# Chunked delta-rule attention block with output projection and gated FFN

A Trainium2 kernel in raw Bass, and a series of changes to it. Each change is traced through the code, then its result is given.

The kernel walks 16 spans of 256 tokens for two batches, two spans per loop trip, with hand-placed semaphores whose targets `since(per_span, n)` grow with the span. Dense matmul jobs rotate over four PSUM tensors `D` by `job % 4`, and tiled 32×32 matmuls rotate over `T`. In each span two sets of 32-row triangular systems are solved in `t_prob`: the vector queue takes the columns below `SPLIT`, GpSimd takes the rest, and on the vector queue set 1 trails set 0 by `LEAD` steps. The solved sets are transposed into `tt`, which shares the buffer `mt` with `m_prob`, and the tensor queue reads `tt` for the W and U groups. Between solve steps the vector queue also adds the output projection and runs `fuse_tile`, which fills the four-slot ring `fuse` that `high_part` and `low_part` split into `f_hi` and `f_lo`.

## The inputs

The reference program's inputs, by name, type and shape:

~~~text
L0_attn_hidden_states: float32 [2, 4096, 512]
L0_attn_Wq: float32 [512, 512]
L0_attn_Wk: float32 [512, 512]
L0_attn_Wv: float32 [512, 512]
L0_attn_Wb: float32 [512, 16]
L0_attn_o_norm_weight: float32 [32]
L0_attn_Wo: float32 [512, 512]
L0_ffn_gate_w: float32 [512, 1536]
L0_ffn_up_w: float32 [512, 1536]
L0_ffn_down_w: float32 [1536, 512]
L0_ffn_gate_scale: float32 [1536]
L0_ffn_up_scale: float32 [1536]
L0_ffn_down_scale: float32 [512]
~~~

## The kernel

This version passes the check below. Parts that the changes do not touch are left out, as marked.

~~~python
import concourse.bass as bass
from concourse import mybir
from contextlib import ExitStack
BATCH, LENGTH, DM = 2, 4096, 512
HEADS, DH = 16, 32
INNER = 1536
P = 128
SPAN_B = 256
SPANS = LENGTH // SPAN_B
TOK = BATCH * SPAN_B
TILES = TOK // P
CHUNK = 32
STEPS = SPAN_B // CHUNK
BC = BATCH * STEPS
QUADS = P // DH
MS = HEADS // QUADS
KT_ = DM // P
IC = INNER // P
LN_EPS = O_EPS = 1e-05
JOB_K, JOB_V, JOB_B, JOB_Q, JOB_WO, JOB_DN = 0, 4, 8, 9, 21, 41
PROJECTIONS = 13
XT_BANKS = [1, 2, 3, 1]
DENSE, XT_FIRST = 49, 4
DONE_XT = 44
TILED = 32
DONE_UW, DONE_CHAIN = 8, 16
V_STEPS, P_STEPS = 160, 100
FUSE_RING = 4
SPLIT = 11
LOW_FIRST = 4
LOW_AT = {18: 1, 30: 2}
LEAD = 15
OUT_AT = {17: 0, 19: 1, 21: 2, 24: 3}
FUSE_AT = {15: 3, 25: 4, 28: 5, 31: 6, 34: 7}
W_AT = {35: 0, 38: 1, 41: 2}
NEWTONS = 3
def gate_up_job(half):
    return 13 + half if half < 8 else 17 + half
def done_dense(job):
    return job if job < JOB_DN + 3 else DENSE - 1
def delta_block_kernel(nc: bass.Bass, x: bass.AP, wq: bass.AP, wk: bass.AP, wv: bass.AP, wb: bass.AP,
                       onw: bass.AP, wo: bass.AP, gate_w: bass.AP, up_w: bass.AP, down_w: bass.AP,
                       gate_s: bass.AP, up_s: bass.AP, down_s: bass.AP, out: bass.AP):
    F32, F16, BF16, I32 = mybir.dt.float32, mybir.dt.float16, mybir.dt.bfloat16, mybir.dt.int32
    ALU = mybir.AluOpType
    ACT = mybir.ActivationFunctionType
    AX = mybir.AxisListType.X
    x_v = x.rearrange("b (i h p) d -> b i p h d", h=2, p=P)
    out_v = out.rearrange("b (i h p) d -> b i p h d", h=2, p=P)
    ctx = ExitStack()
    with ctx:
        def sb(name, shape, dt=F32):
            return ctx.enter_context(nc.sbuf_tensor(name, shape, dt))
        def sem(name):
            return ctx.enter_context(nc.semaphore(name))
        w_hi = sb("w_hi", [P, KT_, 3 * DM + P], F16)
        w_lo = sb("w_lo", [P, KT_, 3 * DM + P], F16)
        wo_hi = sb("wo_hi", [P, MS, DM], F16)
        wo_lo = sb("wo_lo", [P, MS, DM], F16)
        wgu = sb("wgu", [P, KT_, 2 * INNER], F16)
        wd = sb("wd", [P, IC, DM], BF16)
        xs = sb("xs", [P, 2, TILES, DM])
        xt_hi = sb("xt_hi", [P, KT_, TOK], F16)
        xt_lo = sb("xt_lo", [P, KT_, TOK], F16)
        f_hi = sb("f_hi", [P, IC, TOK], F16)
        f_lo = sb("f_lo", [P, IC, TOK], F16)
        sg = sb("sg", [P, 2, TOK])
        fuse = sb("fuse", [P, FUSE_RING, TOK])
        kpv = sb("kpv", [P, 3, MS * BC * DH])
        qt = sb("qt", [P, MS * BC, DH])
        kq = sb("kq", [P, MS * BC, 2, CHUNK])
        at = sb("at", [P, 2048])
        mt = sb("mt", [P, 2048])
        outer_v = sb("outer_v", [P, 512])
        outer_p = sb("outer_p", [P, 256])
        state = sb("state", [P, BATCH, MS, DH])
        bt = sb("bt", [P, BC, CHUNK])
        tb = sb("tb", [P, MS, BC])
        beta = sb("beta", [P, MS * BC])
        ssk, ssq, sso = (sb(n, [P, MS * BC]) for n in ("ssk", "ssq", "sso"))
        rk, ro, newton = (sb(n, [P, MS * BC]) for n in ("rk", "ro", "newton"))
        q_scale = sb("q_scale", [P, 1])
        stats = sb("stats", [P, TILES, 6])
        mv = sb("mv", [P, TILES, 2])
        var_e = sb("var_e", [P, TILES])
        rstd = sb("rstd", [P, TILES])
        ident = sb("ident", [P, P])
        causal = sb("causal", [P, CHUNK])
        ones = sb("ones", [P, 1])
        neg_half = sb("neg_half", [P, MS * BC])
        pos_half = sb("pos_half", [P, IC])
        gs = sb("gs", [P, IC])
        us = sb("us", [P, IC])
        usf = sb("usf", [P, IC])
        row_inv = sb("row_inv", [P, IC])
        row_fs = sb("row_fs", [P, IC])
        bound = sb("bound", [P, 2 * IC])
        b_a = sb("b_a", [P, IC])
        b_b = sb("b_b", [P, IC])
        ds_row = sb("ds_row", [P, DM])
        onw4 = sb("onw4", [P, 1])
        wb_raw = sb("wb_raw", [P, KT_, HEADS])
        amax = sb("amax", [P, 5])
        amax_all = sb("amax_all", [P, 5])
        amax_e = sb("amax_e", [P, 5])
        w_scale = sb("w_scale", [P, 5])
        w_inv = sb("w_inv", [P, 5])
        D = [ctx.enter_context(nc.psum_tensor(f"D{b}", [P, 512], F32)) for b in range(4)]
        T = [ctx.enter_context(nc.psum_tensor(f"T{b}", [P, 512], F32)) for b in range(4)]
        kt, pt, vt = (kpv[:, i, :].rearrange("p (n d) -> p n d", d=DH) for i in range(3))
        t_flat = qt[:, :, :].rearrange("p n d -> p (n d)")
        a_nat = at[:, :].rearrange("p (g n s) -> p g n s", g=2, n=32)
        t_prob = t_flat.rearrange("p (g i c) -> p g i c", g=2, i=CHUNK)
        m_prob = mt[:, :].rearrange("p (g j i) -> p g j i", g=2, j=CHUNK)
        tt = mt[:, :].rearrange("p (n t) -> p n t", t=CHUNK)
        xn = at[:, :].rearrange("p (j d) -> p j d", j=TILES)
        o_hi, o_lo = f_hi[:, IC - MS:, :], f_lo[:, IC - MS:, :]
        kq_flat = kq[:, :, :, :].rearrange("p n a t -> p (n a t)")
        o_t = kq_flat[:, 0:2048].rearrange("p (m n) -> p m n", m=MS)
        o_tok = kq_flat[:, 2048:4096]
        u_v = vt[:, :, :].rearrange("p (m b c) d -> p b c m d", m=MS, b=BATCH)
        ot_v = qt[:, :, :].rearrange("p (m b c) t -> p b c m t", m=MS, b=BATCH)
        sq_acc = f_hi[:, :, :].rearrange("p a b -> p (a b)").bitcast(F32)
        raw = [kq_flat[:, 0:INNER], kq_flat[:, INNER:2 * INNER]]
        magic = [at[:, 0:INNER], mt[:, 0:INNER]]
        vt_flat = vt[:, :, :].rearrange("p n d -> p (n d)")
        dense_done, tiled_done = sem("dense_done"), sem("tiled_done")
        x_loaded, y_stored = sem("x_loaded"), sem("y_stored")
        w_loaded = [sem(f"w_loaded{n}") for n in range(5)]
        small_loaded = sem("small_loaded")
        stage_loaded = [sem(f"stage_loaded{n}") for n in range(2)]
        wd_ready = sem("wd_ready")
        consts = sem("consts")
        amax_ready, amax_summed, scales_ready = sem("amax_ready"), sem("amax_summed"), sem("scales_ready")
        hi_ready, proj_ready = sem("hi_ready"), sem("proj_ready")
        wgu_ready, sq_ready, sq_added = sem("wgu_ready"), sem("sq_ready"), sem("sq_added")
        norms_full, bound2_ready, bound_ready, ffn_ready = (
            sem("norms_full"), sem("bound2_ready"), sem("bound_ready"), sem("ffn_ready"))
        set_v = sem("set_v")
        var_ready, rstd_ready, xn_ready = sem("var_ready"), sem("rstd_ready"), sem("xn_ready")
# ... lines 141 to 143 left out
        ssk_ready, rk_ready, kq_ready = sem("ssk_ready"), sem("rk_ready"), sem("kq_ready")
        m_ready, zero_ready, diag_ready, t_ready = sem("m_ready"), sem("zero_ready"), sem("diag_ready"), sem("t_ready")
        tt_ready, p_ready = sem("tt_ready"), sem("p_ready")
        u_ready, w_ready, r_ready, s_ready = sem("u_ready"), sem("w_ready"), sem("r_ready"), sem("s_ready")
        ws_read, qs_ready, otok_ready = sem("ws_read"), sem("qs_ready"), sem("otok_ready")
        sg_ready, f_ready, fhi_ready, flo_ready = sem("sg_ready"), sem("f_ready"), sem("fhi_ready"), sem("flo_ready")
# ... lines 150 to 153 left out
        def at_span(it, par, per_span, n=0):
            return it * (2 * per_span) + (par * per_span + n)
# ... lines 156 to 184 left out
            def load_x(span, par):
                for b in range(BATCH):
                    sp.dma_start(xs[:, par, 2 * b:2 * b + 2, :], x_v[b, span]).then_inc(x_loaded, 16)
            def store_y(span, par):
                for b in range(BATCH):
                    sp.dma_start(out_v[b, span], xs[:, par, 2 * b:2 * b + 2, :]).then_inc(y_stored, 16)
# ... lines 191 to 209 left out
        def _(pe):
            def quads(out, lhs, rhs, start=True, stop=True):
                for h in range(QUADS):
                    s = slice(32 * h, 32 * h + 32)
                    last = nc.tensor.matmul(out[s], lhs[s], rhs[s], start=start, stop=stop)
                return last
            def transpose_xn(j, bank):
                for k in range(KT_):
                    last = nc.tensor.transpose(D[bank][:, k * P:(k + 1) * P], xn[:, j, k * P:(k + 1) * P], ident[:, :])
                last.then_inc(dense_done, 1)
            def project_out(j, bank):
                n = 0
                for m in range(MS):
                    for o_part, w in ((o_hi, wo_hi), (o_lo, wo_hi), (o_hi, wo_lo)):
                        last = nc.tensor.matmul(D[bank][:, :], o_part[:, m, j * P:(j + 1) * P], w[:, m, :],
                                                start=n == 0, stop=n == 3 * MS - 1)
                        n += 1
                last.then_inc(dense_done, 1)
# ... lines 228 to 240 left out
            def two_spans(it):
                for par in range(2):
                    def since(per_span, n=0):
                        return at_span(it, par, per_span, n)
# ... lines 245 to 274 left out
                    def gate_up(half):
                        bank = take(gate_up_job(half))
                        ic, side = divmod(half, 2)
                        c = side * INNER + ic * P
                        for k in range(KT_):
                            nc.tensor.matmul(D[bank][:, :], wgu[:, k, c:c + P], xt_hi[:, k, :], start=k == 0, stop=False)
                            last = nc.tensor.matmul(D[bank][:, :], wgu[:, k, c:c + P], xt_lo[:, k, :],
                                                    start=False, stop=k == KT_ - 1)
                        last.then_inc(dense_done, 1)
                    def gram(g):
                        pe.wait_ge(kq_ready, since(MS, g // 2 + 1))
                        if g < 4:
                            pe.wait_ge(qs_ready if g < 2 else o_ready, since(STEPS))
                        else:
                            pe.wait_ge(p_ready, since(8, g - 3))
                        pe.nop(nofuse=True)
                        for n in range(8):
                            both = kq_flat.rearrange("p (n t) -> p n t", t=2 * CHUNK)[:, 8 * g + n, :]
                            last = quads(T[g % 4][:, 64 * n:64 * n + 64], both[:, 0:CHUNK], both)
                        last.then_inc(tiled_done, 1)
                    for g in range(8):
                        gram(g)
# ... lines 297 to 303 left out
                    for g in range(8):
# ... lines 305 to 307 left out
                        for n in range(8):
                            pc = 8 * g + n
                            last = quads(T[g % 4][:, 64 * n:64 * n + 64], tt[:, pc, :], kpv[:, 0:3:2, pc * DH:(pc + 1) * DH])
                        last.then_inc(tiled_done, 1)
                        gate_up(16 + g)
                    def down(j, part):
                        bank = (JOB_DN + j) % 4
                        if j == 0:
                            pe.wait_ge(flo_ready, since(IC, 3 * part + 3))
                        for ic in range(3 * part, 3 * part + 3):
                            nc.tensor.matmul(D[bank][:, :], f_hi[:, ic, j * P:(j + 1) * P], wd[:, ic, :], start=ic == 0, stop=False)
                            last = nc.tensor.matmul(D[bank][:, :], f_lo[:, ic, j * P:(j + 1) * P], wd[:, ic, :],
                                                    start=False, stop=ic == IC - 1)
                        if part == 3:
                            last.then_inc(dense_done, 1)
                    for c in range(STEPS):
                        if c == 0:
                            pe.wait_ge(w_ready, since(8, 8))
                        pe.wait_ge(s_ready, since(STEPS, c))
                        pe.wait_ge(*((qs_ready, since(STEPS, c - 1)) if c >= 2 else (u_ready, since(8, 8))))
                        pe.nop(nofuse=True)
                        for b in range(BATCH):
                            for m in range(MS):
                                n, pc = b * MS + m, m * BC + b * STEPS + c
                                last = quads(T[c % 2][:, 64 * n:64 * n + 64], state[:, b, m, :],
                                             kq_flat[:, 64 * pc:64 * pc + 64])
                        last.then_inc(tiled_done, 1)
                        if c % 2 == 0:
                            take(JOB_DN + c // 2)
# ... lines 337 to 341 left out
                        for b in range(BATCH):
                            for m in range(MS):
                                n, pc = b * MS + m, m * BC + b * STEPS + c
                                last = quads(T[2 + c % 2][:, 64 * n:64 * n + 64], vt[:, pc, :],
                                             kpv[:, 0:2, pc * DH:(pc + 1) * DH])
                        last.then_inc(tiled_done, 1)
                        down(c // 2, 2 * (c % 2) + 1)
                        if c == STEPS - 2:
# ... lines 350 to 362 left out
        def _(act):
            def evacuate_xt(j, bank):
                nc.scalar.activation(xt_hi[:, :, j * P:(j + 1) * P], D[bank][:, :].rearrange("p (k n) -> p k n", k=KT_),
                                     ACT.Copy).then_inc(xt_hi_ready, 1)
# ... lines 367 to 385 left out
            def o_squares(it, par):
                act.wait_ge(otok_ready, at_span(it, par, 1, 1))
                nc.scalar.activation(flat(pt), o_tok, ACT.Square, scale=q_scale[:, :]).then_inc(o_sq, 1)
            def o_high(it, par):
                act.wait_ge(ot_ready, at_span(it, par, 1, 1))
                nc.scalar.activation(o_hi, o_t, ACT.Copy).then_inc(ohi_ready, 1)
            def two_spans(it):
                for par in range(2):
                    def since(per_span, n=0):
                        return at_span(it, par, per_span, n)
                    def full(job):
                        act.wait_ge(dense_done, since(DENSE, XT_FIRST + done_dense(job) + 1))
                        return job % 4
# ... lines 399 to 411 left out
                    def high_part(ic):
                        act.wait_ge(f_ready, since(IC, ic + 1))
                        nc.scalar.activation(f_hi[:, ic, :], fuse[:, ic % FUSE_RING, :], ACT.Copy).then_inc(fhi_ready, 1)
                    def silu_gate(ic):
                        bank = full(gate_up_job(2 * ic))
                        nc.scalar.activation(sg[:, ic % 2, :], D[bank][:, :], ACT.Silu,
                                             scale=gs[:, ic:ic + 1]).then_inc(sg_ready, 1)
                        if ic % 8:
                            high_part(ic - 1)
                    def copy_u(g):
                        act.wait_ge(w_ready, since(8, g + 1))
                        nc.scalar.activation(vt[:, 8 * g:8 * g + 8, :],
                                             T[g % 4][:, :].rearrange("p (n a d) -> p n a d", n=8, a=2)[:, :, 1, :],
                                             ACT.Copy).then_inc(u_ready, 1)
# ... lines 426 to 447 left out
        def _(pool):
# ... lines 449 to 458 left out
            for h in range(QUADS):
                c = causal[32 * h:32 * h + 32, :]
                nc.gpsimd.affine_select(out=c, in_=c, compare_op=ALU.is_ge, fill=0.0, base=0,
                                        pattern=[[1, CHUNK]], channel_multiplier=-1).then_inc(consts, 1)
                pool.wait_ge(consts, 4 + h)
            pool.wait_ge(var_ready, 1)
# ... lines 465 to 490 left out
            def o_norm(it, par, step, after_last):
                pool.wait_ge(sso_ready, at_span(it, par, 1, 1))
                inverse_root(sso[:, :], ro[:, :], step, after_last).then_inc(ro_ready, 1)
            def o_low(it, par):
                pool.wait_ge(ohi_ready, at_span(it, par, 1, 1))
                nc.gpsimd.tensor_tensor(o_lo, o_t, o_hi, ALU.subtract).then_inc(olo_ready, 1)
            def two_spans(it):
                for par in range(2):
                    def since(per_span, n=0):
                        return at_span(it, par, per_span, n)
                    steps = [0]
                    def step(ins):
                        ins.then_inc(p_step, 1)
                        steps[0] += 1
                    def after_last():
                        pool.wait_ge(p_step, since(P_STEPS, steps[0]))
                        pool.nop(nofuse=True)
                    o_norm(it, par, step, after_last)
# ... lines 509 to 511 left out
                    def low_part(ic):
                        pool.wait_ge(fhi_ready, since(IC, ic + 1))
                        pool.nop(nofuse=True)
                        nc.gpsimd.tensor_tensor(f_lo[:, ic, :], fuse[:, ic % FUSE_RING, :], f_hi[:, ic, :],
                                                ALU.subtract).then_inc(flo_ready, 1)
# ... lines 517 to 522 left out
                    for s in range(2):
                        pool.wait_ge(m_ready, since(2, s + 1))
                        if s:
                            pool.wait_ge(t_ready, since(2, 1))
                        pool.nop(nofuse=True)
                        for j in range(SPLIT, CHUNK - 1):
                            rows, cols = CHUNK - 1 - j, j + 1 - SPLIT
                            shape = [P, rows, cols]
                            tmp = outer_p[:, 0:rows * cols].rearrange("p (i c) -> p i c", c=cols)
                            if j > SPLIT:
                                after_last()
                            step(nc.gpsimd.tensor_tensor(tmp, m_prob[:, s, j, j + 1:].unsqueeze(2).to_broadcast(shape),
                                                         t_prob[:, s, j, SPLIT:j + 1].unsqueeze(1).to_broadcast(shape), ALU.mult))
                            after_last()
                            rest = t_prob[:, s, j + 1:, SPLIT:j + 1]
                            ins = nc.gpsimd.tensor_tensor(rest, rest, tmp, ALU.subtract)
                            if j < CHUNK - 2:
                                step(ins)
                            else:
                                ins.then_inc(t_ready, 1)
                            if s == 0 and j in LOW_AT:
                                low_part(LOW_AT[j])
                        if s == 0:
                            for ic in range(1 + len(LOW_AT), LOW_FIRST):
                                low_part(ic)
                    for ic in range(LOW_FIRST, IC):
                        low_part(ic)
                    assert steps[0] == P_STEPS, steps
                    def add_down(j):
                        pool.wait_ge(dn_ready, since(TILES, j + 1))
                        pool.nop(nofuse=True)
                        nc.gpsimd.tensor_tensor(xs[:, par, j, :], xs[:, par, j, :], fuse[:, j % 2, :], ALU.add).then_inc(acc_ready, 1)
# ... lines 555 to 562 left out
            def last_step(ins):
                ins.then_inc(p_step, 1)
                count[0] += 1
            def after_last():
                pool.wait_ge(p_step, P_STEPS * SPANS + count[0])
            o_norm(SPANS // 2, 0, last_step, after_last)
            o_low(SPANS // 2, 0)
        @block.vector
        def _(dve):
            def layer_norm_stats(j, par):
                return nc.vector.bn_stats(stats[:, j, :], xs[:, par, j, :])
            def layer_norm_apply(j, par):
                return nc.vector.tensor_scalar(xn[:, j, :], xs[:, par, j, :], mv[:, j, 0:1], rstd[:, j:j + 1],
                                               ALU.subtract, ALU.mult)
            def low_xt(j, bank):
                nc.vector.tensor_tensor(xt_lo[:, :, j * P:(j + 1) * P], D[bank][:, :].rearrange("p (k n) -> p k n", k=KT_),
                                        xt_hi[:, :, j * P:(j + 1) * P], ALU.subtract).then_inc(xt_lo_ready, 1)
            done = [0]
            def one(ins):
                ins.then_inc(set_v, 1)
                done[0] += 1
                dve.wait_ge(set_v, done[0])
# ... lines 585 to 630 left out
            def round_piece(n):
                w, c = raw[n % 2], magic[n % 2]
                dve.wait_ge(stage_loaded[n % 2], 16 * (n // 2 + 1))
                one(nc.vector.tensor_scalar(c.bitcast(I32), w.bitcast(I32), 0x7F800000, None, ALU.bitwise_and))
                one(nc.vector.tensor_scalar(c, c, 2.0 ** -6, 1.5 * 2.0 ** 20, ALU.max, ALU.mult))
                one(nc.vector.tensor_tensor(w, w, c, ALU.add))
                return w, c
# ... lines 638 to 668 left out
            def o_by_token(it, par):
                dve.wait_ge(o_ready, at_span(it, par, STEPS))
                nc.vector.transpose(o_tok, flat(qt)).then_inc(otok_ready, 1)
            def root_guess(x, y):
                return nc.vector.tensor_scalar(y.bitcast(I32), x.bitcast(I32), -0.5, float(0x5F3759DF), ALU.mult, ALU.add)
            def o_sums(it, par, after, step):
                dve.wait_ge(o_sq, at_span(it, par, 1, 1))
                after(step(nc.vector.tensor_reduce(sso[:, :], pt[:, :, :], AX, ALU.add)))
                after(step(nc.vector.scalar_tensor_tensor(sso[:, :], sso[:, :], 1.0 / DH, ssq[:, :], ALU.mult, ALU.add)))
                root_guess(sso[:, :], ro[:, :]).then_inc(sso_ready, 1)
            def o_scale(it, par, step):
                dve.wait_ge(ro_ready, at_span(it, par, 1, 1))
                o3 = o_tok.rearrange("p (n d) -> p n d", d=DH)
                return step(nc.vector.scalar_tensor_tensor(o3, o3, q_scale[:, :], per_token(ro), ALU.mult, ALU.mult))
            def two_spans(it):
                for par in range(2):
                    def since(per_span, n=0):
                        return at_span(it, par, per_span, n)
                    steps = [0]
                    def step(ins):
                        ins.then_inc(v_step, 1)
                        steps[0] += 1
                        return steps[0]
                    def after(n):
                        dve.wait_ge(v_step, since(V_STEPS, n))
                    def full(job):
                        dve.wait_ge(dense_done, since(DENSE, XT_FIRST + done_dense(job) + 1))
                        return job % 4
                    def group(t, m):
                        return flat(t)[:, m * TOK:(m + 1) * TOK]
                    def to_tokens(job, dst, ready):
                        bank = full(job)
                        nc.vector.transpose(dst, D[bank][:, :]).then_inc(ready, 1)
                    def to_width(m, side):
                        src = (kt, qt)[side]
                        ins = nc.vector.transpose(kq[:, m * BC:(m + 1) * BC, side, :], group(src, m).rearrange("p (n d) -> p n d", d=DH))
                        if side:
                            ins.then_inc(kq_ready, 1)
                    def q_sum(m):
                        dve.wait_ge(q_sq, since(MS, m + 1))
                        step(nc.vector.tensor_reduce(ssq[:, m * BC:(m + 1) * BC], pt[:, m * BC:(m + 1) * BC, :], AX, ALU.add))
                    o_by_token(it, par)
                    to_tokens(JOB_K + 0, group(kt, 0), k_raw)
                    to_tokens(JOB_K + 1, group(kt, 1), k_raw)
                    o_sums(it, par, after, step)
                    to_tokens(JOB_K + 2, group(kt, 2), k_raw)
                    to_tokens(JOB_K + 3, group(kt, 3), k_raw)
                    n = o_scale(it, par, step)
                    dve.wait_ge(k_sq, since(1, 1))
                    k_sum = step(nc.vector.tensor_reduce(ssk[:, :], at[:, :].rearrange("p (n d) -> p n d", d=DH), AX, ALU.add))
                    after(k_sum)
                    k_sum = step(nc.vector.tensor_scalar(ssk[:, :], ssk[:, :], 1e-24, None, ALU.max))
                    after(k_sum)
                    root_guess(ssk[:, :], rk[:, :]).then_inc(ssk_ready, 1)
                    to_tokens(JOB_V + 0, group(vt, 0), v_raw)
                    nc.vector.transpose(kq_flat[:, 0:2048], o_tok).then_inc(ot_ready, 1)
                    for m in range(1, MS):
                        to_tokens(JOB_V + m, group(vt, m), v_raw)
                    dve.wait_ge(rk_ready, since(1, 1))
                    n = step(nc.vector.scalar_tensor_tensor(kt[:, :, :], kt[:, :, :], w_inv[:, 1:2], per_token(rk), ALU.mult, ALU.mult))
                    to_tokens(JOB_B, bt[:, :, :].rearrange("p c q -> p (c q)"), b_raw)
                    after(n)
                    dve.wait_ge(olo_ready, since(1, 1))
                    for m in range(MS):
                        to_width(m, 0)
                    dve.wait_ge(tb_ready, since(1, 1))
                    step(nc.vector.tensor_scalar(beta[:, :], tb[:, :, :].rearrange("p m c -> p (m c)"), 0.5, 0.5, ALU.mult, ALU.add))
                    for m in range(MS):
                        to_tokens(JOB_Q + m, group(qt, m), q_raw)
                        dve.wait_ge(q_raw, since(MS, m + 1))
                        to_width(m, 1)
                        if m:
                            q_sum(m - 1)
                    q_sum(MS - 1)
                    after(steps[0])
                    step(nc.vector.tensor_scalar(ssq[:, :], ssq[:, :], 1e-24, O_EPS, ALU.max, ALU.mult))
                    def fuse_tile(ic):
                        bank = full(gate_up_job(2 * ic + 1))
                        dve.wait_ge(sg_ready, since(IC, ic + 1))
                        dve.wait_ge(flo_ready, since(IC, max(0, ic + 1 - FUSE_RING)))
                        nc.vector.scalar_tensor_tensor(fuse[:, ic % FUSE_RING, :], D[bank][:, :], usf[:, ic:ic + 1], sg[:, ic % 2, :],
                                                       ALU.mult, ALU.mult).then_inc(f_ready, 1)
                    def read_gram(g):
                        dve.wait_ge(tiled_done, since(TILED, g + 1))
                        both = T[g % 4][:, :].rearrange("p (n a t) -> p n a t", n=8, a=2)
                        n0 = 8 * (g % 4)
                        step(nc.vector.tensor_tensor(a_nat[:, g // 4, n0:n0 + 8, :], both[:, :, 0, :],
                                                     beta[:, 8 * g:8 * g + 8].unsqueeze(2).to_broadcast([P, 8, CHUNK]), ALU.mult))
                        nc.vector.tensor_tensor(pt[:, 8 * g:8 * g + 8, :], both[:, :, 1, :],
                                                causal[:, :].unsqueeze(1).to_broadcast([P, 8, CHUNK]), ALU.mult).then_inc(p_ready, 1)
                    def by_problem(s):
                        after(steps[0])
                        nc.vector.transpose(m_prob[:, s], a_nat[:, s].rearrange("p n j -> p j n")).then_inc(m_ready, 1)
                    solved = [0, 0]
                    columns = lambda j: (CHUNK - 1 - j, min(j + 1, SPLIT))
                    def row_products(s, j):
                        shape = [P, *columns(j)]
                        tmp = outer_v[:, 256 * s:256 * s + shape[1] * shape[2]].rearrange("p (i c) -> p i c", c=shape[2])
                        after(solved[s])
                        solved[s] = step(nc.vector.tensor_tensor(tmp, m_prob[:, s, j, j + 1:].unsqueeze(2).to_broadcast(shape),
                                                                 t_prob[:, s, j, 0:shape[2]].unsqueeze(1).to_broadcast(shape), ALU.mult))
                    def off_rows(s, j):
                        rows, cols = columns(j)
                        tmp = outer_v[:, 256 * s:256 * s + rows * cols].rearrange("p (i c) -> p i c", c=cols)
                        rest = t_prob[:, s, j + 1:, 0:cols]
                        after(solved[s])
                        solved[s] = step(nc.vector.tensor_tensor(rest, rest, tmp, ALU.subtract))
                    def solve_steps(j0, j1):
                        for j in range(j0, j1):
                            row_products(0, j)
                            off_rows(0, j)
                    def t_transposed(s):
                        after(solved[s])
                        dve.wait_ge(t_ready, since(2, s + 1))
                        nc.vector.transpose(tt[:, 32 * s:32 * s + 32, :].rearrange("p n t -> p t n"), t_prob[:, s]).then_inc(tt_ready, 1)
                    def read_w(g):
                        dve.wait_ge(tiled_done, since(TILED, DONE_UW + g + 1))
                        nc.vector.transpose(kq[:, 8 * g:8 * g + 8, 0, :],
                                            T[g % 4][:, :].rearrange("p (n a d) -> p n a d", n=8, a=2)[:, :, 0, :]).then_inc(w_ready, 1)
                        if g in (2, 4, 6):
                            fuse_tile(7 + g // 2)
                    def add_out(j):
                        bank = full(JOB_WO + j)
                        y = xs[:, 1 - par, j, :]
                        nc.vector.scalar_tensor_tensor(y, D[bank][:, :], w_inv[:, 4:5], y, ALU.mult, ALU.add).then_inc(wo_added, 1)
                    for g in range(8):
                        read_gram(g)
                        if g in (2, 4, 6):
                            fuse_tile(g // 2 - 1)
                        if g == 3:
                            dve.wait_ge(zero_ready, since(1, 1))
                            for s in range(2):
                                ins = nc.vector.transpose(t_flat[:, 1024 * s:1024 * (s + 1):CHUNK + 1], beta[:, 32 * s:32 * s + 32])
                            ins.then_inc(diag_ready, 1)
                            by_problem(0)
                            dve.wait_ge(diag_ready, since(1, 1))
                            dve.wait_ge(m_ready, since(2, 1))
                        if g > 3:
                            solve_steps(LEAD * (g - 4) // 4, LEAD * (g - 3) // 4)
                    by_problem(1)
                    dve.wait_ge(acc_ready, since(TILES, 0))
                    dve.wait_ge(m_ready, since(2, 2))
                    for j in range(LEAD, CHUNK - 1 + LEAD):
                        sets = [(s, j - s * LEAD) for s in range(2) if j - s * LEAD < CHUNK - 1]
                        for s, i in sets:
                            row_products(s, i)
                        for s, i in sets:
                            off_rows(s, i)
                        if j in OUT_AT:
                            add_out(OUT_AT[j])
                        if j in FUSE_AT:
                            fuse_tile(FUSE_AT[j])
                        if j == CHUNK - 1:
                            t_transposed(0)
                        if j in W_AT:
                            read_w(W_AT[j])
                    t_transposed(1)
                    for g in range(len(W_AT), 8):
                        read_w(g)
                    fuse_tile(IC - 1)
                    def read_down(j):
                        bank = full(JOB_DN + j)
                        if j == 0:
                            dve.wait_ge(flo_ready, since(IC, IC))
                        dve.wait_ge(acc_ready, since(TILES, max(0, j - 1)))
                        nc.vector.tensor_tensor(fuse[:, j % 2, :], D[bank][:, :], ds_row[:, :], ALU.mult).then_inc(dn_ready, 1)
                    for c in range(STEPS):
                        halves = lambda bank: bank[:, :].rearrange("p (b m a t) -> p b m a t", b=BATCH, m=MS, a=2)
                        blocks = lambda tmp: tmp[:, 0:256].rearrange("p (b m t) -> p b m t", b=BATCH, m=MS)
                        dve.wait_ge(tiled_done, since(TILED, DONE_CHAIN + 2 * c + 1))
                        nc.vector.transpose(blocks(outer_v), halves(T[c % 2])[:, :, :, 0, :]).then_inc(ws_read, 1)
                        if c == 0:
                            dve.wait_ge(u_ready, since(8, 8))
                        dve.wait_ge(ws_read, since(STEPS, c + 1))
                        u = u_v[:, :, c]
                        nc.vector.tensor_tensor(u, u, blocks(outer_v), ALU.subtract).then_inc(r_ready, 1)
                        if c == 0:
                            dve.wait_ge(x_loaded, since(32, 64))
                            dve.nop(nofuse=True)
                            step(layer_norm_stats(0, 1 - par))
                            step(layer_norm_stats(1, 1 - par))
                        elif c == 1:
                            step(layer_norm_stats(2, 1 - par))
                            step(layer_norm_stats(3, 1 - par))
                        elif c == 2:
                            after(steps[0])
                            dve.nop(nofuse=True)
                            for j in range(TILES):
                                step(nc.vector.bn_aggr(mv[:, j, :], stats[:, j, :]))
                            after(steps[0])
                            nc.vector.tensor_scalar(var_e[:, :], mv[:, :, 1], LN_EPS, None, ALU.add).then_inc(var_ready, 1)
                        elif c in (3, 4):
                            dve.wait_ge(rstd_ready, since(1, 2))
                            for j in (2 * c - 6, 2 * c - 5):
                                layer_norm_apply(j, 1 - par).then_inc(xn_ready, 1)
                        dve.wait_ge(tiled_done, since(TILED, DONE_CHAIN + 2 * c + 2))
                        n = step(nc.vector.transpose(blocks(outer_p), halves(T[2 + c % 2])[:, :, :, 0, :]))
                        after(n)
                        nc.vector.tensor_tensor(state[:, :, :, :], state[:, :, :, :], blocks(outer_p), ALU.add).then_inc(s_ready, 1)
                        dve.wait_ge(qs_ready, since(STEPS, c + 1))
                        nc.vector.tensor_tensor(ot_v[:, :, c], ot_v[:, :, c], halves(T[2 + c % 2])[:, :, :, 1, :],
                                                ALU.add).then_inc(o_ready, 1)
                        if c in (2, 4, 6):
                            read_down(c // 2 - 1)
                        if c == STEPS - 2:
                            for j in range(TILES):
                                dve.wait_ge(xt_hi_ready, since(TILES, TILES + j + 1))
                                low_xt(j, XT_BANKS[j])
                    read_down(3)
                    assert steps[0] == V_STEPS, steps
            two_spans(0)
            with dve.Fori(1, SPANS // 2) as it:
                two_spans(it)
            o_by_token(SPANS // 2, 0)
            count = [0]
            def last_step(ins):
                ins.then_inc(v_step, 1)
                count[0] += 1
                return count[0]
            def last_after(n):
                dve.wait_ge(v_step, V_STEPS * SPANS + n)
            o_sums(SPANS // 2, 0, last_after, last_step)
            last_after(o_scale(SPANS // 2, 0, last_step))
            nc.vector.transpose(kq_flat[:, 0:2048], o_tok).then_inc(ot_ready, 1)
            dve.wait_ge(acc_ready, TILES * SPANS)
            for j in range(TILES):
                dve.wait_ge(dense_done, XT_FIRST + SPANS * DENSE + j + 1)
                y = xs[:, 1, j, :]
                nc.vector.scalar_tensor_tensor(y, D[j][:, :], w_inv[:, 4:5], y, ALU.mult, ALU.add).then_inc(wo_added, 1)
_INS = ['L0_attn_hidden_states', 'L0_attn_Wq', 'L0_attn_Wk', 'L0_attn_Wv', 'L0_attn_Wb', 'L0_attn_o_norm_weight',
        'L0_attn_Wo', 'L0_ffn_gate_w', 'L0_ffn_up_w', 'L0_ffn_down_w', 'L0_ffn_gate_scale', 'L0_ffn_up_scale',
        'L0_ffn_down_scale']
def kernel(**inputs):
    import numpy as _np
    import concourse.bacc as _bacc
    from concourse import mybir as _mybir
    from concourse.bass_utils import run_bass_kernel_spmd as _run
    nc = _bacc.Bacc("TRN2", target_bir_lowering=False, num_devices=1)
    arrays, args = {}, []
    for name in _INS:
        a = _np.ascontiguousarray(inputs[name])
        arrays[f"in_{name}_dram"] = a
        args.append(nc.dram_tensor(f"in_{name}_dram", a.shape, _mybir.dt.from_np(a.dtype), kind="ExternalInput").ap())
    out = nc.dram_tensor("out_0_dram", (BATCH, LENGTH, DM), _mybir.dt.float32, kind="ExternalOutput").ap()
    delta_block_kernel(nc, *args, out)
    r = _run(nc, [arrays], core_ids=[0])
    return r.results[0]["out_0_dram"]
~~~

## The check

Each version is built for the chip and then run in the instruction-level simulator with its race detector on. The run must end, and the outputs must be finite and agree with the reference within bounds. A version can fail by a data race (a PSUM bank conflict among them), a semaphore race, a deadlock, NaN or inf, wrong values, a read of memory that it has not written, or a refusal by the build. The simulator fills memory that was never written with NaN and refuses most reads of bytes that still belong to an earlier tile.

## Change 1, to the kernel above

~~~diff
--- before.py
+++ after.py
@@ -29,10 +29,10 @@
 SPLIT = 11
 LOW_FIRST = 4
 LOW_AT = {18: 1, 30: 2}
-LEAD = 15
-OUT_AT = {17: 0, 19: 1, 21: 2, 24: 3}
-FUSE_AT = {15: 3, 25: 4, 28: 5, 31: 6, 34: 7}
-W_AT = {35: 0, 38: 1, 41: 2}
+LEAD = 12
+OUT_AT = {14: 0, 16: 1, 18: 2, 21: 3}
+FUSE_AT = {12: 3, 24: 4, 27: 5, 30: 6, 33: 7}
+W_AT = {34: 0, 37: 1, 40: 2}
 NEWTONS = 3
 def gate_up_job(half):
     return 13 + half if half < 8 else 17 + half
@@ -818,13 +818,16 @@
                             add_out(OUT_AT[j])
                         if j in FUSE_AT:
                             fuse_tile(FUSE_AT[j])
-                        if j == CHUNK - 1:
-                            t_transposed(0)
-                        if j in W_AT:
-                            read_w(W_AT[j])
+                    after(steps[0])
+                    dve.wait_ge(t_ready, since(1, 1))
+                    t_transposed(0)
                     t_transposed(1)
-                    for g in range(len(W_AT), 8):
-                        read_w(g)
+                    for g in range(8):
+                        dve.wait_ge(tiled_done, since(TILED, DONE_UW + g + 1))
+                        nc.vector.transpose(kq[:, 8 * g:8 * g + 8, 0, :],
+                                            T[g % 4][:, :].rearrange("p (n a d) -> p n a d", n=8, a=2)[:, :, 0, :]).then_inc(w_ready, 1)
+                        if g in (2, 4, 6):
+                            fuse_tile(7 + g // 2)
                     fuse_tile(IC - 1)
                     def read_down(j):
                         bank = full(JOB_DN + j)
~~~

The change sets `LEAD` to 12, re-times `OUT_AT` and `FUSE_AT`, and moves `t_transposed(0)` and every read of the W groups behind the solve loop. Two things are to be checked: whether everything the vector queue waits on before `t_transposed(0)` can arrive without `tt_ready`, and whether the `t_ready` waits cover all GpSimd work on `t_prob[:, 0]` and `m_prob[:, 0]` before `tt` is written.

Ahead of `t_transposed(0)` the loop calls `add_out(0)` to `add_out(3)`, dense jobs 21 to 24, and `fuse_tile(3)` to `fuse_tile(7)`, whose last job is `gate_up_job(15)`, 32. The tensor loop that reads `tt` issues `gate_up(16 + g)`, jobs 33 to 40, so every awaited `dense_done` count lies below that loop's first. Job 32 shares `D[0]` with job 28, which `fuse_tile(5)` reads at `j` = 27. `fuse_tile(7)` at 33 awaits `flo_ready` 4, reached with `low_part(3)`, which GpSimd issues right after its set 0. These waits stand clear of `tt_ready`.

`tt[:, 0:32]` covers the bytes of `m_prob[:, 0]`. GpSimd's set-0 subtract at `j` = 30 increments `t_ready`, and the `after_last()` calls before it complete every earlier product and subtract. In span k the added wait asks for k+1; the one inside `t_transposed(0)` asks for 2k+1 and decides. `after(steps[0])` covers the vector columns.

`fuse_tile` still runs 3 + 5 + 3 + 1 = 12 times, and `w_ready` still gets eight increments.

Verdict: it passes the check.

Result: the version passed the check.

## Change 2, to the kernel above

~~~diff
--- before.py
+++ after.py
@@ -29,10 +29,10 @@
 SPLIT = 11
 LOW_FIRST = 4
 LOW_AT = {18: 1, 30: 2}
-LEAD = 15
-OUT_AT = {17: 0, 19: 1, 21: 2, 24: 3}
-FUSE_AT = {15: 3, 25: 4, 28: 5, 31: 6, 34: 7}
-W_AT = {35: 0, 38: 1, 41: 2}
+LEAD = 8
+OUT_AT = {10: 0, 12: 1, 14: 2, 17: 3}
+FUSE_AT = {8: 3, 20: 4, 24: 5, 28: 6, 32: 7}
+W_AT = {34: 0, 36: 1, 38: 2}
 NEWTONS = 3
 def gate_up_job(half):
     return 13 + half if half < 8 else 17 + half
@@ -785,8 +785,6 @@
                         dve.wait_ge(tiled_done, since(TILED, DONE_UW + g + 1))
                         nc.vector.transpose(kq[:, 8 * g:8 * g + 8, 0, :],
                                             T[g % 4][:, :].rearrange("p (n a d) -> p n a d", n=8, a=2)[:, :, 0, :]).then_inc(w_ready, 1)
-                        if g in (2, 4, 6):
-                            fuse_tile(7 + g // 2)
                     def add_out(j):
                         bank = full(JOB_WO + j)
                         y = xs[:, 1 - par, j, :]
@@ -825,6 +823,8 @@
                     t_transposed(1)
                     for g in range(len(W_AT), 8):
                         read_w(g)
+                        if g in (2, 4, 6):
+                            fuse_tile(7 + g // 2)
                     fuse_tile(IC - 1)
                     def read_down(j):
                         bank = full(JOB_DN + j)
~~~

The change lowers `LEAD` to 8, re-times the three schedule tables, and moves the `fuse_tile(7 + g // 2)` calls from `read_w` into the loop that follows `t_transposed(1)`. Two things are to be checked: whether set 0 is fully solved when `t_transposed(0)` runs at `j == CHUNK - 1`, and whether `fuse_tile` runs once for each `ic` below `IC`, so that `f_ready` gets `IC` increments per span.

With `LEAD` 8 the calls `solve_steps(...)` for `g` 4 to 7 take set 0 through steps 0 to 7. The loop starts at `j` = 8 and keeps set 0 in `sets` while `j < CHUNK - 1`, so step 30 is issued one pass before `j` = 31. `t_transposed(0)` then awaits `after(solved[0])` and GpSimd's `t_ready`. This place holds.

`fuse_tile` runs for 0 to 2 in the gram loop, for 3 to 7 from `FUSE_AT`, and for 11 at the end. The moved call sits in `for g in range(len(W_AT), 8)`, which starts at 3, so it gives 9 and 10. `read_w(2)` runs from `W_AT` and no longer fuses: tile 8 is missing, and `f_ready` gets 11 increments.

`high_part(11)` on the scalar queue awaits 12. The next increment is the following span's `fuse_tile(0)`, behind `read_down(0)`, which awaits `flo_ready` 12. That needs `low_part(11)`, which awaits `fhi_ready` 12 from `high_part(11)`. The circle closes. `high_part(8)` also copies a stale slot 0, but values are compared only after the run ends.

Verdict: it deadlocks.

Result: the version deadlocked.

~~~text
DeadlockException: Deadlock detected!
simulate(): machine quiescent with 27 timeline(s) still parked — deadlock:
  core 0 I-101: parked on SemWait { wait: SyncWait { sync_type: semaphore, id: 162, ant_name: Some("wo_added"), wait_mode: sem_ge_reg, wait_value: None, wait_reg: Some("SP_tmp_98") }, receive_overhead_ns: 0 }
  core 0 I-10537: parked on SemWait { wait: SyncWait { sync_type: semaphore, id: 154, ant_name: Some("qs_ready"), wait_mode: sem_ge_imm, wait_value: Some(1), wait_reg: None }, receive_overhead_ns: 7 }
  core 0 I-10539: parked on DeviceAcquire { device: Engine { engine: DVE, component: WAIT_STAGE }, role: OTHER, parts: DeviceParts { mask: 65535, mode: 0 } }
  core 0 I-10541: parked on DeviceAcquire { device: Engine { engine: DVE, component: WAIT_STAGE }, role: OTHER, parts: DeviceParts { mask: 65535, mode: 0 } }
[cut]
~~~

## Change 3, to the kernel above

~~~diff
--- before.py
+++ after.py
@@ -29,10 +29,10 @@
 SPLIT = 11
 LOW_FIRST = 4
 LOW_AT = {18: 1, 30: 2}
-LEAD = 15
-OUT_AT = {17: 0, 19: 1, 21: 2, 24: 3}
-FUSE_AT = {15: 3, 25: 4, 28: 5, 31: 6, 34: 7}
-W_AT = {35: 0, 38: 1, 41: 2}
+LEAD = 8
+OUT_AT = {10: 0, 12: 1, 14: 2, 17: 3}
+FUSE_AT = {8: 3, 20: 4, 24: 5, 28: 6, 32: 7}
+W_AT = {34: 0, 36: 1, 38: 2}
 NEWTONS = 3
 def gate_up_job(half):
     return 13 + half if half < 8 else 17 + half
~~~

The change lowers `LEAD` from 15 to 8 and moves the entries of `OUT_AT`, `FUSE_AT` and `W_AT` to earlier values of `j`. Two things are to be checked: whether every table key falls inside `range(LEAD, CHUNK - 1 + LEAD)`, and whether the `flo_ready` count that `fuse_tile(8)` awaits inside `read_w(2)` can be reached before `t_transposed(1)` is issued.

`range(LEAD, CHUNK - 1 + LEAD)` is 8 to 38. `OUT_AT` holds 10, 12, 14 and 17, `FUSE_AT` holds 8, 20, 24, 28 and 32, and `W_AT` holds 34, 36 and 38. All fall inside, and so does `j` = 31 for `t_transposed(0)`, one pass after set 0's step 30. `solve_steps` covers steps 0 to 7 before the loop, so no step is lost. `fuse_tile` runs for 0 to 2, 3 to 7, 8 to 10 and 11, twelve times.

`fuse_tile(8)` at `j` = 38 awaits `flo_ready` 5, reached with `low_part(4)`, the first call after GpSimd's set 1. That set awaits `m_ready` 2, given by `by_problem(1)` before the loop, and `t_ready` 1, given by GpSimd itself; in `t_prob` it reads only columns 11 and up. `low_part(4)` awaits `high_part(4)`, released by `fuse_tile(4)` at `j` = 20.

`fuse_tile(8)` also reads job 34, issued after W group 1. Groups 0 to 2 use `tt` blocks 0 to 23, all written by `t_transposed(0)`. `t_transposed(1)` is therefore not needed here.

Verdict: it passes the check.

Result: the version passed the check.

## Change 4, on top of change 3

~~~diff
--- before.py
+++ after.py
@@ -785,8 +785,6 @@
                         dve.wait_ge(tiled_done, since(TILED, DONE_UW + g + 1))
                         nc.vector.transpose(kq[:, 8 * g:8 * g + 8, 0, :],
                                             T[g % 4][:, :].rearrange("p (n a d) -> p n a d", n=8, a=2)[:, :, 0, :]).then_inc(w_ready, 1)
-                        if g in (2, 4, 6):
-                            fuse_tile(7 + g // 2)
                     def add_out(j):
                         bank = full(JOB_WO + j)
                         y = xs[:, 1 - par, j, :]
~~~

The change removes from `read_w` the condition on `g` and the `fuse_tile(7 + g // 2)` call under it. Two things are to be checked: whether each up-projection result in `D` is read before the tensor queue takes its bank again, and whether the remaining `fuse_tile` calls give `f_ready` the `IC` increments per span that `high_part` counts on.

`gate_up(17)` is job 34 and writes `D[2]`; its one reader in the version it starts from is `fuse_tile(8)`, called in `read_w(2)`. `gate_up(21)`, issued after W group 5, is job 38 and calls `take` for `D[2]` again. With the call gone, job 34 stays unread there. Group 6, which `read_w(6)` awaits as `tiled_done` 15, sits on the tensor queue behind that `take`.

The remaining calls are `fuse_tile` 0 to 2 in the gram loop, 3 to 7 from `FUSE_AT`, and 11 at the end: nine per span against `IC` = 12. The ninth increment of `f_ready` belongs to `fuse_tile(11)`, behind `read_w(6)` and `read_w(7)`.

The scalar queue closes the circle. `silu_gate(9)` ends with `high_part(8)`, which awaits `f_ready` 9 while the count is 8. `silu_gate(10)` and `silu_gate(11)` carry `high_part(9)` and `high_part(10)`, which ask for more, and that queue is strict FIFO, so `sg_ready` cannot reach 12. `fuse_tile(11)` awaits exactly `sg_ready` 12 before it can give the ninth `f_ready`. Each side waits for the other.

Verdict: it deadlocks.

Result: the version deadlocked.

~~~text
DeadlockException: Deadlock detected!
simulate(): machine quiescent with 35 timeline(s) still parked — deadlock:
  core 0 I-101: parked on SemWait { wait: SyncWait { sync_type: semaphore, id: 162, ant_name: Some("wo_added"), wait_mode: sem_ge_reg, wait_value: None, wait_reg: Some("SP_tmp_98") }, receive_overhead_ns: 0 }
  core 0 I-10508: parked on SemWait { wait: SyncWait { sync_type: semaphore, id: 101, ant_name: Some("tiled_done"), wait_mode: sem_ge_imm, wait_value: Some(15), wait_reg: None }, receive_overhead_ns: 7 }
  core 0 I-10510: parked on DeviceAcquire { device: Engine { engine: DVE, component: WAIT_STAGE }, role: OTHER, parts: DeviceParts { mask: 65535, mode: 0 } }
  core 0 I-10513: parked on DeviceAcquire { device: Engine { engine: DVE, component: WAIT_STAGE }, role: OTHER, parts: DeviceParts { mask: 65535, mode: 0 } }
[cut]
~~~
